# Start-up reorder in the GNN edge sort: digit preparation split between VectorE and GpSimd, PE count/rank/placement windows moved earlier

A Trainium2 kernel in raw Bass, reviewed for correctness before it was run.

## The reference

~~~python
import numpy as np
import jax
import jax.numpy as jnp
def _softmax(x, axis=-1):
    return jax.nn.softmax(x, axis=axis)
def _gelu(x):
    return jax.nn.gelu(x, approximate=True)
def _silu(x):
    return jax.nn.silu(x)
def _sigmoid(x):
    return jax.nn.sigmoid(x)
def _layernorm(x, axis=-1, eps=1e-05):
    m = jnp.mean(x, axis=axis, keepdims=True)
    v = jnp.var(x, axis=axis, keepdims=True)
    return (x - m) / jnp.sqrt(v + eps)
def _scatter_add(tgt, idx, src, axis=0):
    return tgt.at[idx].add(src)
def _segment_sum(src, seg, n):
    return jax.ops.segment_sum(src, seg, n)
kernel_name = 'mk_gnn_ffn_d1_gnn_r8_7a94a8'
def setup_inputs(seed: int=0):
    np.random.seed(seed)
    _w = jnp.asarray
    def _rec_inputs():
        import jax
        import jax.numpy as jnp
        _gk = jax.random.key(seed)
        x = -0.0003713 + 1 * jax.random.normal(jax.random.fold_in(_gk, 1), (6250, 256), jnp.float32)
        src = jax.random.randint(jax.random.fold_in(_gk, 2), (100000,), 0, 6250, jnp.int32)
        dst = jnp.minimum((6250 * jax.random.uniform(jax.random.fold_in(_gk, 3), (100000,)) ** 2.0).astype(jnp.int32), 49999)
        _o = jnp.argsort(dst, stable=True)
        src = src[_o]
        dst = dst[_o]
        return (x, src, dst)
    x, src, dst = _rec_inputs()
    def _L0_gnn_setup():
        import jax, jax.numpy as jnp
        import numpy as np
        N, E, D_IN, D_OUT = (6250, 200000, 256, 256)
        key = jax.random.key(seed)
        k1, k2, k3, k4, k5, k6 = jax.random.split(key, 6)
        x = jax.random.normal(k1, (N, D_IN), dtype=jnp.float32)
        edge_index = jax.random.randint(k2, (2, E), 0, N, dtype=jnp.int64)
        s = 1.0 / np.sqrt(D_IN)
        W1 = jax.random.uniform(k3, (D_OUT, D_IN), minval=-s, maxval=s, dtype=jnp.float32)
        b1 = jax.random.uniform(k4, (D_OUT,), minval=-s, maxval=s, dtype=jnp.float32)
        W2 = jax.random.uniform(k5, (D_OUT, D_IN), minval=-s, maxval=s, dtype=jnp.float32)
        b2 = jax.random.uniform(k6, (D_OUT,), minval=-s, maxval=s, dtype=jnp.float32)
        return {'x': x, 'W1': W1, 'b1': b1, 'W2': W2, 'b2': b2, 'edge_index': edge_index}
    _L0_gnn_all = _L0_gnn_setup()
    _L0_gnn_in = {k: v for k, v in _L0_gnn_all.items() if k in ('W1', 'b1', 'W2', 'b2')}
    del _L0_gnn_all
    def _L0_ffn_setup():
        import jax, jax.numpy as jnp
        import numpy as np
        B, S, D, H, E, K = (8, 1024, 256, 1024, 8, 2)
        key = jax.random.key(seed)
        ks = jax.random.split(key, 7)
        s_in = 1.0 / np.sqrt(D)
        s_hid = 1.0 / np.sqrt(H)
        return {'x': jax.random.normal(ks[0], (B, S, D), dtype=jnp.float32), 'Wg': jax.random.uniform(ks[1], (E, D), jnp.float32, -s_in, s_in), 'bg': jax.random.uniform(ks[2], (E,), jnp.float32, -s_in, s_in), 'W1': jax.random.uniform(ks[3], (E, H, D), jnp.float32, -s_in, s_in), 'b1': jax.random.uniform(ks[4], (E, H), jnp.float32, -s_in, s_in), 'W2': jax.random.uniform(ks[5], (E, D, H), jnp.float32, -s_hid, s_hid), 'b2': jax.random.uniform(ks[6], (E, D), jnp.float32, -s_hid, s_hid)}
    _L0_ffn_all = _L0_ffn_setup()
    _L0_ffn_in = {k: v for k, v in _L0_ffn_all.items() if k in ('Wg', 'bg', 'W1', 'b1', 'W2', 'b2')}
    del _L0_ffn_all
    return {'x': x, 'src': src, 'dst': dst, 'L0_gnn_W1': _L0_gnn_in['W1'], 'L0_gnn_b1': _L0_gnn_in['b1'], 'L0_gnn_W2': _L0_gnn_in['W2'], 'L0_gnn_b2': _L0_gnn_in['b2'], 'L0_ffn_Wg': _L0_ffn_in['Wg'], 'L0_ffn_bg': _L0_ffn_in['bg'], 'L0_ffn_W1': _L0_ffn_in['W1'], 'L0_ffn_b1': _L0_ffn_in['b1'], 'L0_ffn_W2': _L0_ffn_in['W2'], 'L0_ffn_b2': _L0_ffn_in['b2']}
def reference(x, src, dst, L0_gnn_W1, L0_gnn_b1, L0_gnn_W2, L0_gnn_b2, L0_ffn_Wg, L0_ffn_bg, L0_ffn_W1, L0_ffn_b1, L0_ffn_W2, L0_ffn_b2):
    import jax
    import jax.numpy as jnp
    def _L0_gnn_ref(x, W1, b1, W2, b2, edge_index):
        import jax, jax.numpy as jnp
        import numpy as np
        N, E, D_IN, D_OUT = (6250, 200000, 256, 256)
        dst = edge_index[0]
        nbr = edge_index[1]
        n = x.shape[0]
        agg = jax.ops.segment_sum(x[nbr], dst, num_segments=n)
        cnt = jax.ops.segment_sum(jnp.ones((nbr.shape[0],), x.dtype), dst, num_segments=n)
        mean = agg / jnp.maximum(cnt, 1.0)[:, None]
        return x @ W1.T + b1 + mean @ W2.T + b2
    def _L0_ffn_ref(x, Wg, bg, W1, b1, W2, b2):
        import jax, jax.numpy as jnp
        import numpy as np
        B, S, D, H, E, K = (8, 1024, 256, 1024, 8, 2)
        gate_scores = jnp.einsum('bsd,ed->bse', x, Wg) + bg
        topk_scores, topk_idx = jax.lax.top_k(gate_scores, K)
        topk_probs = jax.nn.softmax(topk_scores, axis=-1)
        combine = jnp.sum(topk_probs[..., None] * jax.nn.one_hot(topk_idx, E, dtype=x.dtype), axis=-2)
        out = jnp.zeros_like(x)
        for e in range(E):
            h = jax.nn.relu(jnp.einsum('bsd,hd->bsh', x, W1[e]) + b1[e])
            y = jnp.einsum('bsh,dh->bsd', h, W2[e]) + b2[e]
            out = out + combine[..., e:e + 1] * y
        return out
    edge_index = jnp.stack([src, dst])
    x = x + _L0_gnn_ref(_layernorm(x, axis=-1), L0_gnn_W1, L0_gnn_b1, L0_gnn_W2, L0_gnn_b2, edge_index)
    x = x + _L0_ffn_ref(_layernorm(x, axis=-1)[None], L0_ffn_Wg, L0_ffn_bg, L0_ffn_W1, L0_ffn_b1, L0_ffn_W2, L0_ffn_b2)[0]
    return x
_drawn_inputs = setup_inputs
def setup_inputs(seed=0):
    import zlib
    import numpy as np
    out = dict(_drawn_inputs(seed))
    spreads = {}
    factors = {'L0_ffn_b1': 6.405, 'L0_ffn_b2': 5.036}
    for name, (base, spread) in spreads.items():
        noise = np.random.default_rng([zlib.crc32(name.encode()), seed]).standard_normal(out[name].shape)
        drawn = base * np.exp(spread * noise) if base else spread * noise
        out[name] = jnp.asarray(drawn.astype(out[name].dtype))
    for name, factor in factors.items():
        out[name] = (out[name] * factor).astype(out[name].dtype)
    return out
~~~

## The kernel before

This version passed the check below.

Parts that the change does not touch are left out, as marked.

~~~python
from contextlib import ExitStack
import concourse.bass as bass
from concourse import mybir
ALU = mybir.AluOpType
ACT = mybir.ActivationFunctionType
AX = mybir.AxisListType
F32 = mybir.dt.float32
F16 = mybir.dt.float16
I32 = mybir.dt.int32
ENG = mybir.EngineType
P = 128
N = 6250
D = 256
DK = D // P
H = 1024
HB = H // P
E = 8
K = 2
EDGES = 100000
NT = -(-N // P)
TAIL = N - (NT - 1) * P
U = 7
NB = NT // U
NP = NT * P
W = D + 1
EPS = 1e-5
EP = 125
EC = EDGES // EP
COLS = [128, 176, 240, 256]
NG = len(COLS)
COL0 = [sum(COLS[:g]) for g in range(NG + 1)]
HALVES = 2
UNIT = HALVES * P
UNITS = [-(-EP * c // UNIT) for c in COLS]
UNIT0 = [sum(UNITS[:g]) for g in range(NG + 1)]
CH = [HALVES * u for u in UNITS]
SEGS = [-(-(u + NT - 1) // 8) * 8 for u in UNITS]
SEG0 = [sum(SEGS[:g]) for g in range(NG + 1)]
RUN = SEGS[0:NG - 1] + [UNITS[NG - 1] + NT - 1]
ALL = SEG0[NG - 1] + RUN[NG - 1]
CHMAX, UMAX, SMAX = max(CH), max(UNITS), max(SEGS)
COUNTS = 1023
assert SEG0[NG] <= COUNTS
RU = 8
BACK = 4
WIDE = 16
BW = NT + 1
TH = WIDE // 2 * BW
RT = [c // WIDE for c in COLS]
RT0 = [sum(RT[:g]) for g in range(NG + 1)]
OH0 = [2 * a for a in RT0]
PC = 8
BY_ACT = 4
FIRST_PLACED = (33, 50)
PT = [c // PC for c in COLS]
PT0 = [sum(PT[:g]) for g in range(NG + 1)]
OHB = 3
QUAD = 4
SEG_BANKS = (0, 1, 2, 3, 6, 7)
NPS = len(SEG_BANKS)
YB = 12
AHEAD = 10
BY_DVE = 4
LAG = 2
FAR = 4
PB = 3
def parts_of(span):
    a, b = 8 * span // 100, 42 * span // 100
    return (0, a), a + LAG + 1, (a + LAG + 2, b), b + LAG + 1, (b + LAG + 2, span - FAR + LAG)
COUNT, START, RANK, WHERE, PLACE = zip(*(parts_of(n - 16) for n in SEGS[0:NG - 1]))
TABLE = [(r[1] + 6, r[1] + 10, r[1] + 14, n - 15, n - 11, n - 7) for r, n in zip(RANK, SEGS)]
SELF = (4, 118)
PAIRS = -(-NT // 2)
STEPS = 2 * PAIRS + 4
def blocks_of(p):
    return range(2 * p, min(2 * p + 2, NT))
def added_in(t):
    return 2 * (t // 2) + 5
FIRST = UNITS[NG - 1] - 3
DRAIN = FIRST + NT + 18
TINY = 1e-30
assert SELF[1] + 4 <= FIRST
UE = U * E
CHUNK = [0, 14, 35, 42, 49]
NCH = len(CHUNK) - 1
LATE = 35
TC = 7
RX = 3
NA = 10
RING3 = SEG0[NG - 1] + FIRST
RANKED = 32
LATE_BESIDE = {0: range(35, 37), 1: range(37, 42), 2: range(42, 47), 3: range(47, 49)}
TAKEN = (3, 8)
# ... lines 94 to 97 left out
NOWHERE = 1 << 20
T = 128
TT = T // P
def most_blocks(n, buckets, size):
    return (n + buckets * (size - 1)) // size
TILES = most_blocks(K * N, E, T)
SLOTS = (TILES + TILES % 2) * T
SC = SLOTS // P
PAIRED = TILES // 2
COLS_E = K * NT
TX = -(-COLS_E // TC)
FB = CHUNK[1]
COLS_A = K * FB
TA = COLS_A // TC
SB = SC - NA
# ... lines 113 to 115 left out
class Count:
# ... lines 117 to 120 left out
    def up(self):
        self.k += 1
        return self.k
def share(window, total, k):
    a, b = window
    if not a <= k < b:
        return range(0)
    return range(total * (k - a) // (b - a), total * (k - a + 1) // (b - a))
def gnn_moe(nc, x, xt, src, dst, gw1t, gw2t, gb1, gb2, wgt, bg, w1, b1, w2, b2, out):
    ytab = nc.dram_tensor("ytab", [NP, D], F32, kind="Internal").ap()
    xtab = nc.dram_tensor("xtab", [NP + 1, D], F32, kind="Internal").ap()
    ptab = nc.dram_tensor("ptab", [K * NP, 1], F32, kind="Internal").ap()
    xtab_a = nc.dram_tensor("xtab_a", [FB * P + 1, D], F32, kind="Internal").ap()
    ptab_a = nc.dram_tensor("ptab_a", [COLS_A * P, 1], F32, kind="Internal").ap()
    with ExitStack() as ctx:
        def sb(name, shape, dt=F32):
            return ctx.enter_context(nc.sbuf_tensor(name, shape, dt))
        def sem(name):
            return ctx.enter_context(nc.semaphore(name))
        bank = [ctx.enter_context(nc.psum_tensor(f"bank{i}", [P, 512], F32)) for i in range(8)]
# ... lines 141 to 168 left out
        ROOM = 23100
# ... lines 170 to 235 left out
        XT = 4
# ... lines 237 to 272 left out
        gstage, sstage, pstage = (take(2 * TT, I32).rearrange("p (b n) -> p b n", b=2) for _ in range(3))
        weight = take(2 * TT).rearrange("p (b n) -> p b n", b=2)
        prob_rows = take(P)
        assert room[0] <= free_to, (room[0], free_to)
        w1b = agg[:, 0:2 * DK * H].rearrange("p (b k h) -> p b k h", b=2, k=DK)
        a = 2 * DK * H
        w2b = agg[:, a:a + 2 * HB * D].rearrange("p (b k d) -> p b k d", b=2, k=HB)
        a += 2 * HB * D
        b2b = agg[:, a:a + 2 * D].rearrange("p (b d) -> p b d", b=2)
        a += 2 * D
        b1b = agg[:, a:a + 2 * HB].rearrange("p (b k) -> p b k", b=2)
        a += 2 * HB
        xg = agg[:, a:a + 2 * TT * D].rearrange("p (b n d) -> p b n d", b=2, n=TT)
        FREED = -(-a // W)
        FREED_X = -(-(a + 2 * TT * D) // W)
        G = range(NG)
        s_const, s_tail0, s_clear, s_src, s_dst, s_w, s_w2t = (sem(n) for n in (
            "consts", "tail_zeroed", "sums_cleared", "src_in", "dst_in", "weights_in", "w2t_in"))
        s_x = [sem(f"x_in{i}") for i in range(NB)]
        s_sumx, s_lm, s_lma, s_sqx, s_std, s_rstd = (sem(n) for n in ("summed", "less_mean", "less_mean_by_act", "squared", "std", "rstd"))
        s_w2s, s_w2c = sem("w2_summed"), sem("w2_centred")
        s_mm, s_y = (sem(n) for n in ("linear_done", "y_copied"))
        s_xt = [sem(f"xt_in{i}") for i in range(NB)]
        s_yst = [sem(f"y_stored{b}") for b in range(3)]
        s_ones = sem("row_ones")
        s_v = sem("vector_steps")
        s_oho, s_ohf, s_s0 = (sem(n) for n in (
            "block_onehots", "block_onehots_used", "starts_ready"))
        s_ta, s_tb, s_ma, s_mb, s_c3, s_where = (sem(n) for n in (
            "ranks_a", "ranks_b", "picked_a", "picked_b", "starts_kept", "positions_ready"))
        s_q, s_c, s_vd, s_va, s_pt, s_ple = (sem(n) for n in (
            "onehots_q", "onehots_c", "scaled_by_vector", "scaled_by_scalar", "tile_placed", "group_placed"))
        s_ge, s_e1, s_unit, s_e3, s_low, s_rowtab, s_lane, s_e6, s_laneT, s_e8, s_tab = (sem(n) for n in (
            "steps_ready", "segment_blocks", "segment_units", "segment_bounds", "bounds_kept", "rows_listed",
            "lanes_listed", "lanes_turned", "lanesT_kept", "lanes_picked", "tables_ready"))
        s_row = [sem(f"rows_in{r}") for r in range(RU)]
        s_units, s_free, s_oh16, s_oh, s_agg, s_sum = (sem(n) for n in ("units_in", "units_free", "onehot16_ready", "onehot_ready", "segment_multiplied", "segment_summed"))
# ... lines 310 to 317 left out
        s_dif, s_exp = sem("difference"), sem("exp_done")
        s_tot, s_sums, s_qx, s_cx, s_qv, s_cv, s_px, s_pl = (sem(n) for n in (
            "totals_e", "totals_summed", "onehots_qx", "onehots_cx", "onehots_qv", "onehots_cv", "tile_placed_x", "placed_e"))
        s_gidx, s_route, s_kept = sem("gather_routed"), sem("routed"), sem("first_totals_kept")
        s_pass = sem("passed")
        s_gst, s_sst = sem("gather_staged"), sem("scatter_staged")
        s_g2, s_sc2 = [sem(f"tokens_in{b}") for b in (0, 1)], [sem(f"tokens_out{b}") for b in (0, 1)]
        s_w1, s_w2 = [sem(f"w1_in{b}") for b in (0, 1)], [sem(f"w2_in{b}") for b in (0, 1)]
        s_ft, s_fx, s_fh, s_fr, s_fy, s_fo = (sem(n) for n in (
            "ffn_transposed", "ffn_xT", "ffn_hidden", "ffn_relu", "ffn_out", "ffn_biased"))
        s_prob, s_pT, s_prow, s_ptab = (sem(n) for n in ("weights_ready", "weights_turned", "weight_rows", "weights_stored"))
        s_pst, s_pg, s_fb = sem("weights_staged"), [sem(f"weights_in{b}") for b in (0, 1)], sem("ffn_unweighted")
        s_out = sem("h_stored")
        xt_cols = xt.rearrange("(k p) n -> p k n", p=P)
        x_v = x[0:(NT - 1) * P, :].rearrange("(t p) d -> p t d", p=P)
        y_v = ytab.rearrange("(t p) d -> p t d", p=P)
        xt_v = xtab[1:NP + 1, :].rearrange("(t p) d -> t p d", p=P)
        xa_v = xtab_a[1:FB * P + 1, :].rearrange("(t p) d -> t p d", p=P)
        def row_of(t):
            return node[:, t, :]
        def tile_x(j):
            return (j * TC, 0, NA) if j < TA else ((j - TA) * TC, NA, SC)
        def hidden_bank(j, m):
            return bank[1 + (j * HB + m) % 3] if isinstance(j, int) and j < NA else bank[1 + m % 4]
        def out_bank(j, b):
            return bank[7] if isinstance(j, int) and j < NA else bank[5 + b]
        def loaded(eng, table, a, n, top_value):
            _, at = nc.values_load_multi_w_load_instructions(
                table[0:1, a:a + n], engines=[eng], min_val=0, max_val=top_value,
                skip_runtime_bounds_check_because="the table's own making bounds it")
            return at
        block = ctx.enter_context(nc.Block())
        @block.sync
        def _(sp):
            sp.dma_start(src_i[0:EP, :], src.rearrange("(p c) -> p c", p=EP)).then_inc(s_src, 16)
            sp.dma_start(dst_i[0:EP, :], dst.rearrange("(p c) -> p c", p=EP)).then_inc(s_dst, 16)
            def store_y(j):
                n = min(4, NT - 4 * j)
# ... lines 356 to 372 left out
            store_y(3)
            sp.dma_start(gb[:, 0], gb1.rearrange("(a n) -> a n", a=1).to_broadcast([P, D])).then_inc(s_w, 16)
            sp.dma_start(gb[:, 1], gb2.rearrange("(a n) -> a n", a=1).to_broadcast([P, D])).then_inc(s_w, 16)
            store_y(4)
            sp.dma_start(gate_w[:, :, :], wgt.rearrange("p (k e) -> p k e", e=E)).then_inc(s_w, 16)
            sp.dma_start(gate_b[:, :], bg.rearrange("(a n) -> a n", a=1).to_broadcast([P, E])).then_inc(s_w, 16)
            store_y(5)
            sp.dma_start(xtab[0:1, :], x[0:1, :]).then_inc(s_w, 16)
# ... lines 381 to 383 left out
            def free(v):
                g = max(g for g in G if UNIT0[g] <= v)
                k = v - UNIT0[g]
                if k % 16 == 0:
                    sp.wait_ge(s_tab, g + 1)
                    sp.sem_inc(s_pass)
                    done[:] = [n_segs & COUNTS for n_segs in loaded(ENG.SP, until[g % 2], k, min(16, UNITS[g] - k), 2 * SEG0[NG])]
                sp.wait_ge(s_agg, done[k % 16] if k < UNITS[g] - 1 else SEG0[g] + RUN[g])
                sp.sem_inc(s_free)
            done = []
            for v in range(UNIT0[NG]):
                sp.wait_ge(s_row[v % RU], 16 * HALVES * (v // RU + 1))
                sp.sem_inc(s_units)
                if v >= BACK:
                    free(v - BACK)
# ... lines 399 to 403 left out
            sp.wait_ge(s_texp, 1)
            def weights(j, b, first):
                e = sp.value_load(texp[0:1, bass.ds(j, 1)], min_val=0, max_val=E - 1)
                new = 1
                if not first:
                    new = e != sp.value_load(texp[0:1, bass.ds(j - 2, 1)], min_val=0, max_val=E - 1)
                    sp.wait_ge(s_fh, (j - 1) * HB)
                    sp.wait_ge(s_fr, (j - 1) * HB)
                    sp.sem_inc(s_pass)
                sp.dma_start(w1b[:, b].rearrange("p k h -> p (k h)"),
                             w1[bass.ds(e, 1)].rearrange("e p n -> (e p) n"), cond=new).then_inc(s_w1[b], 16)
                sp.dma_start(b1b[:, b], b1[bass.ds(e, 1)].rearrange("e p n -> (e p) n"), cond=new).then_inc(s_w1[b], 16)
                if not first:
                    sp.wait_ge(s_fo, j - 1)
                    sp.sem_inc(s_pass)
                sp.dma_start(w2b[:, b].rearrange("p k d -> p (k d)"),
                             w2[bass.ds(e, 1)].rearrange("e p n -> (e p) n"), cond=new).then_inc(s_w2[b], 16)
                sp.dma_start(b2b[:, b], b2[bass.ds(e, 1), :].to_broadcast([P, D]), cond=new).then_inc(s_w2[b], 16)
            for j in range(NA):
                weights(j, j % 2, j < 2)
# ... lines 424 to 434 left out
            sp.wait_ge(s_texp, 2)
            sp.sem_inc(s_pass)
            with sp.Fori(NA // 2, PAIRED) as i:
                for b in range(2):
# ... lines 439 to 444 left out
        def _(pool):
# ... lines 446 to 457 left out
            count_up(iota_c[:, :], [[1, 512]])
            count_up(lanes16[:, :], [[1, P]], 1)
            count_up(part[:, 0:1], [[1, 1]], 0, 1)
            count_up(part[:, 1:2], [[1, 1]], P, 1)
            count_up(part[:, 2:3], [[1, 1]], 1, 1)
            pool.wait_ge(s_const, 12)
            def triangle(tile, of, op, a, down_lanes):
                pool.affine_select(out=tile, in_=of, compare_op=op, fill=0.0, base=0,
                                   pattern=[[a, P]], channel_multiplier=down_lanes).then_inc(s_const, 1)
            triangle(ident[:, :], ones[:, :], ALU.is_equal, -1, 1)
            triangle(tri16[:, :], ones16[:, :], ALU.is_gt, 1, -1)
            triangle(rem16[:, :], ones16[:, :], ALU.is_ge, -1, 1)
            triangle(before[:, :], ones[:, :], ALU.is_gt, 1, -1)
            count_up(down[:, :], [[-1, E]], E)
            def means(i):
                at = slice(i * U, (i + 1) * U)
                pool.wait_ge(s_sumx, i + 1)
                pool.tensor_scalar(less_mean[:, at], total[:, at], -1.0 / D, None, ALU.mult).then_inc(s_lm, 1)
            def cleared(i):
                at = slice(i * U, (i + 1) * U)
                pool.wait_ge(s_mm, min((i + 1) * U + 1, NT))
                pool.memset(agg3[:, at, 0:D], 0.0).then_inc(s_clear, 1)
                pool.memset(agg3[:, at, D:W], TINY).then_inc(s_clear, 1)
            for i in range(BY_DVE):
                means(i)
            for i in range(NB):
                cleared(i)
            for b in range(3):
                pool.wait_ge(s_yst[b], 16 * (5 if b == 0 else 4))
            pool.memset(rows[:, :, :, D:W], 1.0).then_inc(s_ones, 1)
            for g in G:
                pool.wait_ge(s_rowtab, g + 1)
                for k in range(UNITS[g]):
                    v = UNIT0[g] + k
                    if v >= RU:
                        pool.wait_ge(s_free, v - RU + 1)
                    for h in range(HALVES):
                        c = HALVES * k + h
                        pool.indirect_dma_start(out=rows[:, v % RU, h, 0:D], out_offset=None, in_=ytab[:, :],
                                                in_offset=bass.IndirectOffsetOnAxis(ap=rowidx[g % 2][:, c:c + 1], axis=0)).then_inc(s_row[v % RU], 16)
            for u in range(U):
                pool.wait_ge(s_xa[u], 16 * (FB // U))
            pool.wait_ge(s_h, FREED_X)
            def fetch(j, b, wait):
                pool.wait_ge(s_gst, j + 1)
                if wait:
                    pool.wait_ge(s_ft, j - 1)
                pool.sem_inc(s_pass)
                table = xtab_a if isinstance(j, int) and j < NA else xtab
                for n in range(TT):
                    pool.indirect_dma_start(out=xg[:, b, n, :], out_offset=None, in_=table[:, :],
                                            in_offset=bass.IndirectOffsetOnAxis(ap=gstage[:, b, n:n + 1], axis=0)).then_inc(s_g2[b], 16)
            def fetch_weights(j, b):
                table = ptab_a if isinstance(j, int) and j < NA else ptab
                pool.wait_ge(s_pst, j + 1)
                pool.sem_inc(s_pass)
                for n in range(TT):
                    pool.indirect_dma_start(out=weight[:, b, n:n + 1], out_offset=None, in_=table[:, :],
                                            in_offset=bass.IndirectOffsetOnAxis(ap=pstage[:, b, n:n + 1], axis=0)).then_inc(s_pg[b], 16)
            def deliver(j, b, landed):
                pool.wait_ge(s_sst, j + 1)
                pool.wait_ge(s_fo, j + 1)
                if landed is not None:
                    pool.wait_ge(s_sc2[1 - b], 16 * TT * landed)
                pool.sem_inc(s_pass)
                for n in range(TT):
                    pool.indirect_dma_start(out=out[:, :], out_offset=bass.IndirectOffsetOnAxis(ap=sstage[:, b, n:n + 1], axis=0),
# ... lines 525 to 560 left out
        def _(act):
# ... lines 562 to 566 left out
            def squares(t):
                if t >= BY_DVE * U:
                    act.wait_ge(s_lma, t + 1 - BY_DVE * U)
                elif t % U == 0:
                    act.wait_ge(s_lm, t // U + 1)
# ... lines 572 to 589 left out
            def scaled_column(g, c):
# ... lines 591 to 596 left out
                at = slice(COL0[g] + c, COL0[g] + c + 1)
                act.activation(val[j % PB][0:EP, u, 0, :], ohq[j % PB][0:EP, u, :], ACT.Copy, scale=val1[0:EP, at]).then_inc(s_va, 1)
            for t in range(AHEAD):
                spread(t)
# ... lines 601 to 613 left out
            def turned_in(p):
# ... lines 615 to 617 left out
                n = min(2 * P, N - first)
                act.dma_start(turned2[:, p % 2, :, 0:n], xt_cols[:, :, first:first + n]).then_inc(s_xT1[p % 2], 16)
            def moment(t):
                act.wait_ge(s_h, t + 1)
# ... lines 622 to 772 left out
        def _(pe):
            pe.wait_ge(s_const, 15)
            def count_tile(s, t):
                j = OH0[s] + t
                pe.wait_ge(s_oho, j + 1)
                tile = oh[j % OHB]
                pe.matmul(rank_a[0:1, 0:TH], ones16[0:EP, 0:1], tile[0:EP, 0:TH], start=(t == 0), stop=(t == RT[s] - 1), skip_group_check=True)
                mm = pe.matmul(rank_b[0:1, 0:TH], ones16[0:EP, 0:1], tile[0:EP, TH:2 * TH], start=(t == 0), stop=(t == RT[s] - 1), skip_group_check=True)
                mm.then_inc(s_ohf, 1)
            def rank_part(s, t):
                last = t == RT[s]
                if t == 0:
                    pe.wait_ge(s_s0, s + 1)
# ... lines 786 to 788 left out
                    pe.matmul(rank_b[0:EP, 0:TH], ones[0:1, 0:EP], s0[0:1, 2 + TH:2 + 2 * TH], start=True, stop=False, skip_group_check=True)
                j = OH0[s] + RT[s] + t
                if not last:
                    pe.wait_ge(s_oho, j + 1)
                for half, (b, s_done, s_got) in enumerate(((rank_a, s_ta, s_ma), (rank_b, s_tb, s_mb))):
                    at = slice(half * TH, (half + 1) * TH)
                    if t > 0:
                        pe.wait_ge(s_got, RT0[s] + t)
# ... lines 797 to 838 left out
                mm.then_inc(s_e6, 1)
            def lanes_picked(s):
                pe.wait_ge(s_laneT, s + 1)
                for h in range(HALVES):
                    mm = pe.matmul(misc[:, h * SMAX:h * SMAX + SEGS[s]], laneT[0:UNITS[s], h, :], picked[0:UNITS[s], 0:SEGS[s]], start=True, stop=True, skip_group_check=True)
                mm.then_inc(s_e8, 1)
            def y_part(t):
                i, u = divmod(t, U)
                if t == 0:
                    pe.wait_ge(s_w2c, 1)
                if u == 0:
                    pe.wait_ge(s_xt[i], 16)
                if t >= 4:
                    pe.wait_ge(s_y, t - 3)
                for k in range(DK):
                    mm = pe.matmul(bank[t % 4][:, 0:D], xT[:, i, k, u * P:(u + 1) * P], gw[:, 1, k, :],
                                   start=(k == 0), stop=(k == DK - 1))
                mm.then_inc(s_mm, 1)
            pe.wait_ge(s_w2t, 16)
            for k in range(DK):
                mm = pe.matmul(bank[3][:, 0:D], ones[:, :], gw[:, 1, k, :], start=(k == 0), stop=(k == DK - 1))
            mm.then_inc(s_w2s, 1)
            for t in range(RT[0]):
                count_tile(0, t)
            for t in range(NT + 1):
                if t < NT:
                    y_part(t)
                for r in share((8, 32), RT[0] + 1, t):
                    rank_part(0, r)
                if t == 33:
                    segment_blocks(0)
                if t == 36:
                    segment_bounds(0)
                for c in share(FIRST_PLACED, COLS[0], t):
                    place(0, c)
            lanes_turned(0)
            lanes_picked(0)
            pe.wait_ge(s_ones, 1)
            pe.wait_ge(s_y, NT)
            def self_part(t):
                if t % 2 == 0 and t >= 4:
                    p = t // 2 - 2
                    if p == 0:
                        pe.wait_ge(s_w1c, 2)
                    pe.wait_ge(s_xT1[p % 2], 16 * (p // 2 + 1))
                    if p >= 2:
# ... lines 885 to 1003 left out
            def totals_of_all():
# ... lines 1005 to 1007 left out
                pe.matmul(bank[5][:, 0:NCH * E], ones[:, :], below[:, 0:NCH, :].rearrange("p i e -> p (i e)"), start=False, stop=True).then_inc(s_sums, 1)
            def turn(j, b, half, first):
                pe.wait_ge(s_g2[b], (half + 1) * 16 * TT)
                if not first:
# ... lines 1012 to 1016 left out
            def hidden(j, b, half):
                pe.wait_ge(s_fx, j + 1)
                pe.wait_ge(s_w1[b], (half + 1) * 32)
                for m in range(HB):
# ... lines 1021 to 1027 left out
                    mm.then_inc(s_fh, 1)
            def output(j, b, half, first):
                pe.wait_ge(s_w2[b], (half + 1) * 32)
                if first:
# ... lines 1032 to 1076 left out
        def _(v):
# ... lines 1078 to 1081 left out
            def begun(ins):
                ins.then_inc(s_v, 1)
                n_v.up()
            def settle():
                v.wait_ge(s_v, n_v.value())
            def pairs(a, u, n):
# ... lines 1088 to 1090 left out
            def in_pairs(a):
                return a.rearrange("p u (a r) -> p u a r", r=2)
            def block_onehots(s, t, again):
                j = OH0[s] + (RT[s] if again else 0) + t
                c = COL0[s] + t * WIDE
# ... lines 1096 to 1099 left out
            def starts(s):
                v.wait_ge(s_ohf, OH0[s] + RT[s])
                settle()
                for half, b in enumerate((rank_a, rank_b)):
# ... lines 1104 to 1129 left out
            def positions(s):
                C = COLS[s]
# ... lines 1132 to 1142 left out
            def place_tile(s, i):
# ... lines 1144 to 1156 left out
                c += COL0[s]
                v.tensor_tensor(in_pairs(val[j % PB][0:EP, :, 1, :]), in_pairs(ohq[j % PB][0:EP]), pairs(val2_2[0:EP, c:c + PC, :], PC, P), ALU.mult).then_inc(s_vd, 1)
            def segment_steps(s):
                v.wait_ge(s_c3, s + 1)
# ... lines 1161 to 1165 left out
                begun(v.tensor_scalar(step_b[0:NT, :], ones[0:NT, :], edge_b[0:NT, 1:2], None, ALU.mult))
                step(v.tensor_scalar(floor_i[0:NT, 1:2], floor_i[0:NT, 0:1], 8, None, ALU.logical_shift_right))
                step(v.tensor_scalar(floor_f[0:NT, 0:1], floor_i[0:NT, 1:2], float(UNITS[s] - 1), None, ALU.min))
                step(v.tensor_tensor(floor_f[0:NT, 1:2], floor_f[0:NT, 0:1], part[0:NT, 0:1], ALU.add))
                begun(v.tensor_scalar(ge_seg[0:NT, 0:SEGS[s]], iota_c[0:NT, 0:SEGS[s]], floor_f[0:NT, 1:2], None, ALU.is_ge))
                step(v.tensor_scalar(ge_unit[0:NT, 0:UNITS[s]], iota_c[0:NT, 0:UNITS[s]], floor_f[0:NT, 0:1], None, ALU.is_ge))
                v.sem_inc(s_ge)
            def segment_units(s):
                n, b, last = SEGS[s], s % 2, UNITS[s] - 1
# ... lines 1175 to 1180 left out
                step(v.tensor_tensor(unit[:, 0:n], iota_c[:, 1:n + 1], misc[:, 0:n], ALU.subtract))
                v.sem_inc(s_unit)
                begun(v.tensor_scalar(picked[0:UNITS[s], 0:n], unit[0:UNITS[s], 0:n], float(last), part[0:UNITS[s], 0:1], ALU.min, ALU.is_equal))
                step(v.tensor_scalar(unit_i[0:1, 0:n], unit[0:1, 0:n], float(last), float(UNIT0[s]), ALU.min, ALU.add))
                begun(v.tensor_scalar(need[b][0:1, 0:n // 2], unit_i[0:1, 0:n].rearrange("p (j a) -> p j a", a=2)[:, :, 1], 1, None, ALU.add))
                step(v.tensor_scalar(slot_t[0:1, 0:n], unit_i[0:1, 0:n], RU - 1, None, ALU.bitwise_and))
                begun(v.tensor_scalar(slot[b][0:1, 0:n], slot_t[0:1, 0:n], HALVES * W, None, ALU.mult))
            def segment_bounds(s):
# ... lines 1189 to 1191 left out
                step(v.scalar_tensor_tensor(out=high[:, 0:n], in0=unit[:, 0:n], scalar=-float(UNIT), in1=misc[:, SMAX:SMAX + n], op0=ALU.mult, op1=ALU.add))
                v.sem_inc(s_low)
            def rows_listed(s):
                m = CH[s]
                v.wait_ge(s_ple, s + 1)
                v.wait_ge(s_ohf, OH0[s + 1])
                settle()
                w = [got[k][:, 0:m] for k in range(4)]
                begun(v.tensor_scalar(w[0], placed[:, 0:m], -1.0, None, ALU.add))
                step(v.tensor_copy(w[1], placed[:, 256:256 + m]))
                begun(v.tensor_scalar(w[2], w[1], 7, None, ALU.logical_shift_right))
                step(v.tensor_scalar(w[3], w[1], P - 1, None, ALU.bitwise_and))
                begun(v.tensor_scalar(lane1[:, 0:m], w[3], 1.0, None, ALU.add))
                step(v.scalar_tensor_tensor(out=w[1], in0=w[0], scalar=8.0, in1=w[2], op0=ALU.mult, op1=ALU.add))
                v.sem_inc(s_lane)
                step(v.tensor_scalar(rowidx[s % 2][:, 0:m], w[1], 0.0, None, ALU.max))
                v.sem_inc(s_rowtab)
            def lanes_kept(s):
                v.wait_ge(s_e6, s + 1)
                v.tensor_copy(laneT[0:UNITS[s]].rearrange("p h q -> p (h q)"), misc[0:UNITS[s], 0:HALVES * P]).then_inc(s_laneT, 1)
            def lanes_of(s):
# ... lines 1213 to 1215 left out
                def doubled(a):
                    return a.rearrange("p (k r) -> p k r", r=1).to_broadcast([P, n, 2])
                for h in range(HALVES):
                    begun(v.scalar_tensor_tensor(out=at[h], in0=low[:, 0:n], scalar=part[:, h:h + 1], in1=misc[:, h * SMAX:h * SMAX + n],
                                                 op0=ALU.is_le, op1=ALU.mult))
                settle()
                for h in range(HALVES):
                    begun(v.scalar_tensor_tensor(out=lane2[s % 2][:, 0:n, h, :], in0=doubled(high[:, 0:n]), scalar=part[:, h:h + 1],
                                                 in1=doubled(at[h]), op0=ALU.is_gt, op1=ALU.mult))
                settle()
                v.sem_inc(s_tab)
            def sums(i):
                v.wait_ge(s_x[i], 16 if i < NB - 1 else 32)
                at = slice(i * U, (i + 1) * U)
                v.tensor_reduce(total[:, at], node[:, at, :], AX.X, ALU.add).then_inc(s_sumx, 1)
            def reciprocals(i):
                v.wait_ge(s_std, i + 1)
                v.reciprocal(rstd[:, i * U:(i + 1) * U], std[:, i * U:(i + 1) * U]).then_inc(s_rstd, 1)
            s_, d_, t_ = src_i[0:EP, :], dst_i[0:EP, :], tmp_i[0:EP, :]
            def twice(a, at):
                return a[:, at].rearrange("p (c r) -> p c r", r=1).to_broadcast([EP, at.stop - at.start, 2])
            first, rest = slice(0, COLS[0]), slice(COLS[0], EC)
            v.wait_ge(s_src, 16)
            v.wait_ge(s_const, 15)
            step(v.tensor_scalar(t_, s_, 7, None, ALU.logical_shift_right))
            step(v.tensor_copy(blk2[0:EP, first, :], twice(t_, first)))
            for t in range(3):
                block_onehots(0, t, False)
            sums(0)
            v.wait_ge(s_w2s, 1)
            v.scalar_tensor_tensor(out=gw[:, 1], in0=bank[3][:, 0:D].rearrange("p (a n) -> p a n", a=1).to_broadcast([P, DK, D]),
                                   scalar=-1.0 / D, in1=gw[:, 1], op0=ALU.mult, op1=ALU.add).then_inc(s_w2c, 1)
            for t in range(3, RT[0]):
                block_onehots(0, t, False)
            sums(1)
            starts(0)
            reciprocals(0)
            sums(2)
            step(v.tensor_copy(blk2[0:EP, rest, :], twice(t_, rest)))
            step(v.tensor_scalar(t_, s_, P - 1, None, ALU.bitwise_and))
            v.wait_ge(s_dst, 16)
            step(v.tensor_scalar(s_, d_, 7, 7, ALU.bitwise_and, ALU.logical_shift_left))
            step(v.tensor_tensor(val2_2[0:EP], twice(t_, slice(0, EC)), twice(s_, slice(0, EC)), ALU.add))
            sums(3)
            reciprocals(1)
            for t in range(RT[0] + 1):
                rank_slot(0, t)
                if t == 0:
                    step(v.tensor_scalar(t_, d_, 3, None, ALU.logical_shift_right))
                    step(v.tensor_scalar(val1[0:EP, :], t_, 1.0, None, ALU.add))
                    begun(v.tensor_copy(val1_2[0:EP], twice(val1[0:EP, :], first)))
                if t in (2, 4, 7):
                    reciprocals(2 + (2, 4, 7).index(t))
            positions(0)
            segment_steps(0)
            settle()
            reciprocals(5)
            for i in range(PT[0]):
                place_tile(0, i)
                if i == 1:
                    segment_units(0)
                if i == 6:
                    reciprocals(6)
                if i == 5:
                    segment_bounds(0)
            rows_listed(0)
            lanes_kept(0)
            lanes_of(0)
            v.wait_ge(s_w, 16 * 7)
            begun(v.tensor_tensor(gb[:, 0], gb[:, 0], gb[:, 1], ALU.add))
            def lane_onehots(q):
# ... lines 1287 to 1291 left out
                v.tensor_tensor(onehot16[q % 2].rearrange("p k (m r) -> p k m r", r=2),
                                lanes16[:, :].rearrange("p (a m r) -> p a m r", a=1, r=2).to_broadcast([P, m, P // 2, 2]),
                                lane2[g % 2][:, k:k + QUAD].rearrange("p k h (a r) -> p (k h) a r", a=1).to_broadcast([P, m, P // 2, 2]),
                                ALU.is_equal).then_inc(s_oh16, 1)
            def centred_weights():
                v.wait_ge(s_w1s, 1)
                v.scalar_tensor_tensor(out=gw[:, 0], in0=bank[5][:, 0:D].rearrange("p (a n) -> p a n", a=1).to_broadcast([P, DK, D]),
                                       scalar=-1.0 / D, in1=gw[:, 0], op0=ALU.mult, op1=ALU.add).then_inc(s_w1c, 1)
                v.scalar_tensor_tensor(out=gate_w[:, :, :], in0=bank[5][:, D:D + E].rearrange("p (a n) -> p a n", a=1).to_broadcast([P, DK, E]),
                                       scalar=-1.0 / D, in1=gate_w[:, :, :], op0=ALU.mult, op1=ALU.add).then_inc(s_w1c, 1)
            def self_steps(t):
# ... lines 1303 to 1308 left out
            def biased(i):
                v.wait_ge(s_add1, (i + 1) * U)
                a = node[:, i * U:(i + 1) * U, :]
                v.tensor_tensor(a, a, gb[:, 0:1, :].to_broadcast([P, U, D]), ALU.add).then_inc(s_bias, 1)
            def routing_constants():
                for a, b in zip(CHUNK, CHUNK[1:]):
                    begun(v.tensor_scalar(fresh_of[:, a * E:b * E].rearrange("p (e n) -> p e n", e=E),
                                          iota[:, 0:b - a].rearrange("p (a n) -> p a n", a=1).to_broadcast([P, E, b - a]), 1.0, None, ALU.min))
                begun(v.tensor_scalar(col2, iota[:, 0:COLS_E].rearrange("p (c r) -> p c r", r=1).to_broadcast([P, COLS_E, 2]), float(P), None, ALU.mult))
                begun(v.tensor_scalar(below[:, 0, :], iota[:, 0:E], 0.0, None, ALU.mult))
                begun(v.tensor_scalar(late, part[:, 0:1], float(TAIL), None, ALU.is_lt))
# ... lines 1320 to 1327 left out
            def spread_out(i):
                at = slice(i * U, (i + 1) * U)
                v.wait_ge(s_std2, i + 1)
                step(v.reciprocal(rstd[:, at], std[:, at]))
                v.tensor_tensor(less_mean_scaled[:, at], less_mean[:, at], rstd[:, at], ALU.mult).then_inc(s_rs2, 1)
            def each_expert(a, n):
                return a.rearrange("p (n a) -> p n a", a=1).to_broadcast([P, n, E])
            def each_node(a, n):
                return a.rearrange("p (a e) -> p a e", a=1).to_broadcast([P, n, E])
            def scores(i):
                at = slice(i * U, (i + 1) * U)
                v.wait_ge(s_gate, (i + 1) * U)
                ins = v.tensor_tensor(score[:, at], bank[6 + i % 2][:, 0:UE].rearrange("p (u e) -> p u e", e=E), each_expert(rstd[:, at], U), ALU.mult)
# ... lines 1341 to 1553 left out
            def probabilities():
# ... lines 1555 to 1559 left out
                v.sem_inc(s_prob)
            def copy_xT(j, b, first):
                v.wait_ge(s_ft, j + 1)
                if not first:
                    v.wait_ge(s_fh, (j - 1) * HB)
                v.tensor_copy(xgT[:, b].rearrange("p k n -> p (k n)"), bank[0][:, 0:DK * T]).then_inc(s_fx, 1)
            def copy_out(j, b, half, first):
                v.wait_ge(s_fy, j + 1)
                v.wait_ge(s_w2[b], (half + 1) * 32)
                if not first:
                    v.wait_ge(s_sc2[b], half * 16 * TT)
                v.tensor_tensor(ysb[:, b], out_bank(j, b)[:, 0:TT * D].rearrange("p (n d) -> p n d", d=D),
                                b2b[:, b:b + 1, :].to_broadcast([P, TT, D]), ALU.add).then_inc(s_fb, 1)
                v.wait_ge(s_fb, j + 1)
                v.wait_ge(s_pg[b], (half + 1) * 16 * TT)
# ... lines 1575 to 1615 left out
def kernel(**inputs):
# ... lines 1617 to 1632 left out
    args = [nc.dram_tensor(f"in_{k}", v.shape, mybir.dt.from_np(v.dtype), kind="ExternalInput").ap() for k, v in arrays.items()]
    o = nc.dram_tensor("out_0", (N, D), F32, kind="ExternalOutput").ap()
# ... lines 1635 to 1638 left out
~~~

## The change

The change shortens the prologue that sorts the first group of edges while the neighbour projection `y` is computed. VectorE now builds all eight block one-hots and the starts before the W2 centring, and PE counts them before its W2 column sum. Widening the edge digits into `val2_2` and `val1` moves to GpSimd behind two new semaphores, and one more block of row sums goes to ScalarE (`BY_DVE = 3`). With ranks ready sooner, the rank window becomes `(3, 27)` and placement of group 0 starts at trip 30 instead of 33.

~~~diff
--- before.py
+++ after.py
@@ -50,18 +50,18 @@
 RT0 = [sum(RT[:g]) for g in range(NG + 1)]
 OH0 = [2 * a for a in RT0]
 PC = 8
 BY_ACT = 4
-FIRST_PLACED = (33, 50)
+FIRST_PLACED = (30, 50)
 PT = [c // PC for c in COLS]
 PT0 = [sum(PT[:g]) for g in range(NG + 1)]
 OHB = 3
 QUAD = 4
 SEG_BANKS = (0, 1, 2, 3, 6, 7)
 NPS = len(SEG_BANKS)
 YB = 12
 AHEAD = 10
-BY_DVE = 4
+BY_DVE = 3
 LAG = 2
 FAR = 4
 PB = 3
 def parts_of(span):
@@ -287,8 +287,9 @@
         FREED_X = -(-(a + 2 * TT * D) // W)
         G = range(NG)
         s_const, s_tail0, s_clear, s_src, s_dst, s_w, s_w2t = (sem(n) for n in (
             "consts", "tail_zeroed", "sums_cleared", "src_in", "dst_in", "weights_in", "w2t_in"))
+        s_dig, s_ev = sem("edge_digits"), sem("edge_values")
         s_x = [sem(f"x_in{i}") for i in range(NB)]
         s_sumx, s_lm, s_lma, s_sqx, s_std, s_rstd = (sem(n) for n in ("summed", "less_mean", "less_mean_by_act", "squared", "std", "rstd"))
         s_w2s, s_w2c = sem("w2_summed"), sem("w2_centred")
         s_mm, s_y = (sem(n) for n in ("linear_done", "y_copied"))
@@ -332,8 +333,10 @@
         x_v = x[0:(NT - 1) * P, :].rearrange("(t p) d -> p t d", p=P)
         y_v = ytab.rearrange("(t p) d -> p t d", p=P)
         xt_v = xtab[1:NP + 1, :].rearrange("(t p) d -> t p d", p=P)
         xa_v = xtab_a[1:FB * P + 1, :].rearrange("(t p) d -> t p d", p=P)
+        def twice(a, at):
+            return a[:, at].rearrange("p (c r) -> p c r", r=1).to_broadcast([EP, at.stop - at.start, 2])
         def row_of(t):
             return node[:, t, :]
         def tile_x(j):
             return (j * TC, 0, NA) if j < TA else ((j - TA) * TC, NA, SC)
@@ -472,15 +475,22 @@
             def means(i):
                 at = slice(i * U, (i + 1) * U)
                 pool.wait_ge(s_sumx, i + 1)
                 pool.tensor_scalar(less_mean[:, at], total[:, at], -1.0 / D, None, ALU.mult).then_inc(s_lm, 1)
+            def edge_values():
+                pool.wait_ge(s_dig, 1)
+                pool.tensor_copy(val2_2[0:EP], twice(tmp_i[0:EP, :], slice(0, EC))).then_inc(s_ev, 1)
+                pool.wait_ge(s_dig, 2)
+                pool.tensor_scalar(val1[0:EP, :], dst_i[0:EP, :], 1.0, None, ALU.add).then_inc(s_ev, 1)
             def cleared(i):
                 at = slice(i * U, (i + 1) * U)
                 pool.wait_ge(s_mm, min((i + 1) * U + 1, NT))
                 pool.memset(agg3[:, at, 0:D], 0.0).then_inc(s_clear, 1)
                 pool.memset(agg3[:, at, D:W], TINY).then_inc(s_clear, 1)
             for i in range(BY_DVE):
                 means(i)
+                if i == 1:
+                    edge_values()
             for i in range(NB):
                 cleared(i)
             for b in range(3):
                 pool.wait_ge(s_yst[b], 16 * (5 if b == 0 else 4))
@@ -853,18 +863,18 @@
                 for k in range(DK):
                     mm = pe.matmul(bank[t % 4][:, 0:D], xT[:, i, k, u * P:(u + 1) * P], gw[:, 1, k, :],
                                    start=(k == 0), stop=(k == DK - 1))
                 mm.then_inc(s_mm, 1)
+            for t in range(RT[0]):
+                count_tile(0, t)
             pe.wait_ge(s_w2t, 16)
             for k in range(DK):
                 mm = pe.matmul(bank[3][:, 0:D], ones[:, :], gw[:, 1, k, :], start=(k == 0), stop=(k == DK - 1))
             mm.then_inc(s_w2s, 1)
-            for t in range(RT[0]):
-                count_tile(0, t)
             for t in range(NT + 1):
                 if t < NT:
                     y_part(t)
-                for r in share((8, 32), RT[0] + 1, t):
+                for r in share((3, 27), RT[0] + 1, t):
                     rank_part(0, r)
                 if t == 33:
                     segment_blocks(0)
                 if t == 36:
@@ -1231,42 +1241,39 @@
             def reciprocals(i):
                 v.wait_ge(s_std, i + 1)
                 v.reciprocal(rstd[:, i * U:(i + 1) * U], std[:, i * U:(i + 1) * U]).then_inc(s_rstd, 1)
             s_, d_, t_ = src_i[0:EP, :], dst_i[0:EP, :], tmp_i[0:EP, :]
-            def twice(a, at):
-                return a[:, at].rearrange("p (c r) -> p c r", r=1).to_broadcast([EP, at.stop - at.start, 2])
             first, rest = slice(0, COLS[0]), slice(COLS[0], EC)
             v.wait_ge(s_src, 16)
             v.wait_ge(s_const, 15)
             step(v.tensor_scalar(t_, s_, 7, None, ALU.logical_shift_right))
             step(v.tensor_copy(blk2[0:EP, first, :], twice(t_, first)))
-            for t in range(3):
+            for t in range(RT[0]):
                 block_onehots(0, t, False)
             sums(0)
+            starts(0)
             v.wait_ge(s_w2s, 1)
             v.scalar_tensor_tensor(out=gw[:, 1], in0=bank[3][:, 0:D].rearrange("p (a n) -> p a n", a=1).to_broadcast([P, DK, D]),
                                    scalar=-1.0 / D, in1=gw[:, 1], op0=ALU.mult, op1=ALU.add).then_inc(s_w2c, 1)
-            for t in range(3, RT[0]):
-                block_onehots(0, t, False)
             sums(1)
-            starts(0)
             reciprocals(0)
-            sums(2)
             step(v.tensor_copy(blk2[0:EP, rest, :], twice(t_, rest)))
-            step(v.tensor_scalar(t_, s_, P - 1, None, ALU.bitwise_and))
+            begun(v.tensor_scalar(t_, s_, P - 1, None, ALU.bitwise_and))
             v.wait_ge(s_dst, 16)
+            settle()
             step(v.tensor_scalar(s_, d_, 7, 7, ALU.bitwise_and, ALU.logical_shift_left))
-            step(v.tensor_tensor(val2_2[0:EP], twice(t_, slice(0, EC)), twice(s_, slice(0, EC)), ALU.add))
-            sums(3)
-            reciprocals(1)
+            step(v.tensor_tensor(t_, t_, s_, ALU.add))
+            v.sem_inc(s_dig)
+            step(v.tensor_scalar(d_, d_, 3, None, ALU.logical_shift_right))
+            v.sem_inc(s_dig)
             for t in range(RT[0] + 1):
                 rank_slot(0, t)
-                if t == 0:
-                    step(v.tensor_scalar(t_, d_, 3, None, ALU.logical_shift_right))
-                    step(v.tensor_scalar(val1[0:EP, :], t_, 1.0, None, ALU.add))
-                    begun(v.tensor_copy(val1_2[0:EP], twice(val1[0:EP, :], first)))
-                if t in (2, 4, 7):
-                    reciprocals(2 + (2, 4, 7).index(t))
+                if t == 1:
+                    sums(2)
+                if t in (1, 3, 5, 7):
+                    reciprocals(1 + (1, 3, 5, 7).index(t))
+            v.wait_ge(s_ev, 2)
+            begun(v.tensor_copy(val1_2[0:EP], twice(val1[0:EP, :], first)))
             positions(0)
             segment_steps(0)
             settle()
             reciprocals(5)
~~~

## The check

The check is the build for the chip, then a run in the instruction-level simulator with its race detector on. The run must end, and the outputs must be finite and agree with the reference within bounds. The ways it can end:

A. it passes
B. a data race: two accesses to the same memory (SBUF, PSUM or DRAM) that nothing orders, a PSUM bank conflict among them
C. a semaphore race: a wait that different increments can meet, or an increment or clear that is not ordered with a wait and can change what the wait sees
D. deadlock or hang: instructions wait on each other for ever, whether the build finds the cycle, the simulator stops, or the run times out
E. NaN or inf turns up in an output or on the way
F. wrong values: finite, but they differ from the reference by more than the check allows
G. a read of memory that was never written or still holds another tile's data, or an access out of bounds
H. the build refuses the kernel: no space, an operand or instruction that the hardware rules do not allow, or a check of the builder such as low-precision accumulation
I. the chip stops the program with an error

## The review, before the run

**1. PE against VectorE around `segment_blocks(0)` (least trusted).** The PE trip is: `y_part(t)`, rank parts, `if t == 33: segment_blocks(0)`, `if t == 36: segment_bounds(0)`, then `for c in share(FIRST_PLACED, COLS[0], t): place(0, c)`.

With the old window `(33, 50)`, `segment_blocks(0)` at trip 33 ran before the first placed column. With `(30, 50)` and 128 columns, the trips are:
- t=30: columns 0..5.
- t=31: columns 6..11.
- t=32: `range(128*2//20, 128*3//20)`, which is columns 12..18.
- t=33: `segment_blocks(0)`, then columns 19..24.

A VectorE tile holds `PC = 8` columns, so columns 16..18 belong to tile 2. VectorE runs `place_tile(0, i)` and `if i == 1: segment_units(0)`. Tile 2 is therefore built only after `segment_units(0)`.

`segment_units(0)` reads `misc[:, 0:n]`, which `segment_blocks(0)` on PE writes. It must wait on `s_e1` (its opening lines are not shown).
- PE at t=32 stops at `place(0, 16)`, because tile 2 has no `val`/one-hots.
- VectorE stops after tile 1, because `s_e1` is 0.
- PE would raise `s_e1` only at t=33.

Both queues are in order, so neither can move. The `PB = 3` ring does not help, because tile 2 is never issued.

`segment_bounds` is safe by itself. It is consumed after tile 5, and PE needs only columns 0..37 (tiles 0..4) before t=36.

**2. `reciprocals(5)` before the first tile.** VectorE runs it before `place_tile(0, 0)`. It needs `s_std` at 6, that is block 5 through tile 41. With `AHEAD = 10`, ScalarE probably does `spread(41)` in trip 31 of its copy loop, around `y_copy(31)`.

PE now wants columns 0..5 after `y_part(30)`, before `y_part(31)`. If ScalarE copies before it spreads, or scales columns 0..5 in its own trip 30, this is a second cycle. The old start at 33 left room. The hidden loop decides this one; item 1 does not depend on it.

**3. Rank window.** `share((3, 27), 9, t)` puts parts 0..8 at t = 5, 8, 10, 13, 16, 18, 21, 24, 26. `reciprocals(1..4)` at slots 1, 3, 5, 7 need spreads 13, 20, 27, 34, hence copies up to about 3, 10, 17, 24. PE reaches those trips with rank parts already served by VectorE. No cycle found.

**4. GpSimd hand-off.** `means(2)` now sits behind `edge_values()`, which waits for `s_dig` 1 and 2. VectorE raises both after `reciprocals(0)`, which needs only block 0. `sums(2)` follows at slot 1, before `reciprocals(1)`. No cycle.

`t_` and `d_` are final, through `step`, before each `sem_inc(s_dig)`. VectorE waits `s_ev >= 2` before it reads `val1`, and tiles come later, so readers of `val1` and `val2_2` are ordered. `begun(t_...)` is settled before `s_` is overwritten.

**5. Numerics.** Digits stay below 1024 and `d>>3` plus 1 stays at or below 782. Both are exact in fp16 and fp32. The in-place integer add is far below 2^24.

**6. Banks.** Count tiles use `rank_a`/`rank_b`; the W2 sum uses `bank[3]`. The old order already overlapped them, so they are distinct. `y_part(0)` still waits for `s_w2c`. The one-hot ring has three buffers; PE now drains it first and no longer waits on `s_w2t` there, so the eight straight `block_onehots` can finish.

**7. `BY_DVE`.** The visible users (`means`, `squares`) are parametric. Blocks 0..2 use `s_lm` and the rest use `s_lma`.

**8. Semaphores.** Two are added. There are 256 on the core (the Trainium skill's overview), of which some are reserved; the total is not fully visible, so overflow is only a small risk.

Chances: A 4%, B 2%, C 1%, D 90%, E 0.5%, F 1%, G 0.5%, H 1%, I 0%.
Forecast: D.

## The result

The version deadlocked.

~~~text
DeadlockException: Deadlock detected!
simulate(): machine quiescent with 23 timeline(s) still parked — deadlock:
  core 0 I-10440: parked on SemWait { wait: SyncWait { sync_type: semaphore, id: 148, ant_name: Some("onehots_c"), wait_mode: sem_ge_imm, wait_value: Some(1), wait_reg: None }, receive_overhead_ns: 12 }
  core 0 I-25855: parked on SemWait { wait: SyncWait { sync_type: semaphore, id: 120, ant_name: Some("std"), wait_mode: sem_ge_imm, wait_value: Some(6), wait_reg: None }, receive_overhead_ns: 7 }
  core 0 I-25856: parked on DeviceAcquire { device: Engine { engine: DVE, component: WAIT_STAGE }, role: OTHER, parts: DeviceParts { mask: 65535, mode: 0 } }
  core 0 I-25857: parked on DeviceAcquire { device: Engine { engine: DVE, component: WAIT_STAGE }, role: OTHER, parts: DeviceParts { mask: 65535, mode: 0 } }
  core 0 I-25859: parked on DeviceAcquire { device: Engine { engine: DVE, component: WAIT_STAGE }, role: OTHER, parts: DeviceParts { mask: 65535, mode: 0 } }
  core 0 I-25860: parked on DeviceAcquire { device: Engine { engine: DVE, component: WAIT_STAGE }, role: OTHER, parts: DeviceParts { mask: 65535, mode: 0 } }
  core 0 I-25861: parked on DeviceAcquire { device: Engine { engine: DVE, component: WAIT_STAGE }, role: OTHER, parts: DeviceParts { mask: 65535, mode: 0 } }
  core 0 I-25862: parked on DeviceAcquire { device: Engine { engine: DVE, component: WAIT_STAGE }, role: OTHER, parts: DeviceParts { mask: 65535, mode: 0 } }
  core 0 I-25864: parked on DeviceAcquire { device: Engine { engine: DVE, component: WAIT_STAGE }, role: OTHER, parts: DeviceParts { mask: 65535, mode: 0 } }
  core 0 I-25865: parked on DeviceAcquire { device: Engine { engine: DVE, component: WAIT_STAGE }, role: OTHER, parts: DeviceParts { mask: 65535, mode: 0 } }
  core 0 I-4115: parked on SemWait { wait: SyncWait { sync_type: semaphore, id: 124, ant_name: Some("linear_done"), wait_mode: sem_ge_imm, wait_value: Some(36), wait_reg: None }, receive_overhead_ns: 35 }
  core 0 I-4116: parked on DeviceAcquire { device: Engine { engine: Pool, component: WAIT_STAGE }, role: OTHER, parts: DeviceParts { mask: 65535, mode: 0 } }
  core 0 I-4118: parked on DeviceAcquire { device: Engine { engine: Pool, component: WAIT_STAGE }, role: OTHER, parts: DeviceParts { mask: 65535, mode: 0 } }
  core 0 I-4119: parked on DeviceAcquire { device: Engine { engine: Poo
~~~

## The repair

A later version passed the same check. Against the failing version:

~~~diff
--- before.py
+++ after.py
@@ -869,21 +869,21 @@
             pe.wait_ge(s_w2t, 16)
             for k in range(DK):
                 mm = pe.matmul(bank[3][:, 0:D], ones[:, :], gw[:, 1, k, :], start=(k == 0), stop=(k == DK - 1))
             mm.then_inc(s_w2s, 1)
             for t in range(NT + 1):
                 if t < NT:
                     y_part(t)
                 for r in share((3, 27), RT[0] + 1, t):
                     rank_part(0, r)
+                if t == 30:
+                    segment_blocks(0)
                 if t == 33:
-                    segment_blocks(0)
-                if t == 36:
                     segment_bounds(0)
                 for c in share(FIRST_PLACED, COLS[0], t):
                     place(0, c)
             lanes_turned(0)
             lanes_picked(0)
             pe.wait_ge(s_ones, 1)
             pe.wait_ge(s_y, NT)
             def self_part(t):
                 if t % 2 == 0 and t >= 4:
@@ -1270,24 +1270,25 @@
                 if t == 1:
                     sums(2)
                 if t in (1, 3, 5, 7):
                     reciprocals(1 + (1, 3, 5, 7).index(t))
             v.wait_ge(s_ev, 2)
             begun(v.tensor_copy(val1_2[0:EP], twice(val1[0:EP, :], first)))
             positions(0)
             segment_steps(0)
             settle()
-            reciprocals(5)
             for i in range(PT[0]):
                 place_tile(0, i)
                 if i == 1:
                     segment_units(0)
-                if i == 6:
+                if i == 2:
+                    reciprocals(5)
+                if i == 7:
                     reciprocals(6)
                 if i == 5:
                     segment_bounds(0)
             rows_listed(0)
             lanes_kept(0)
             lanes_of(0)
             v.wait_ge(s_w, 16 * 7)
             begun(v.tensor_tensor(gb[:, 0], gb[:, 0], gb[:, 1], ALU.add))
             def lane_onehots(q):
~~~

## Which parts matter

Each of these was run through the same check:

- only the part of the repair at lines 878 to 880 (from `if t == 33:`) of the failing version: deadlocked, as before
- only the part of the repair at lines 1279 to 1279 (from `reciprocals(5)`) of the failing version: deadlocked, as before
- only the part of the repair at lines 1284 to 1284 (from `if i == 6:`) of the failing version: deadlocked, as before
- the repair without its part at lines 878 to 880 (from `if t == 33:`) of the failing version: deadlocked, as before
- the repair without its part at lines 1279 to 1279 (from `reciprocals(5)`) of the failing version: deadlocked, as before
- the repair without its part at lines 1284 to 1284 (from `if i == 6:`) of the failing version: deadlocked, as before

## Why

**The fault.** `FIRST_PLACED = (30, 50)` lets placement start three trips earlier. Among the steps that kept their old positions are `reciprocals(5)` on VectorE ahead of the first placed tile, and `segment_blocks(0)` on PE at trip 33. Each closes a cycle between in-order queues.

**First cycle, the one in the message.**
- VectorE code order is `positions(0)`, `segment_steps(0)`, `settle()`, `reciprocals(5)`, then `place_tile(0, 0)`.
- `reciprocals(5)` executes `v.wait_ge(s_std, i + 1)` with value 6. The dump shows that wait on `std`, with later DVE instructions queued behind it at `WAIT_STAGE`.
- PE code order at trip 30 is `y_part(30)`, then `share((30, 50), 128, 30)`, which is columns 0 to 5.
- The parked wait for `onehots_c` at 1 fits the first of these columns. Its one-hots come from tile 0, which VectorE has not begun.
- GpSimd waits for `linear_done` at 36, which is `cleared(4)`: `min(5*7+1, 49)`. `cleared(3)` needed 29, so between 29 and 35 products had finished. PE held after `y_part(30)` gives 31, which fits.

The link that closes the ring is that `std` cannot reach 6 while ScalarE waits for the one-hots of tile 0. The ScalarE loop is left out, so this is inferred. The old version had `reciprocals(5)` in the same place and passed with the first column at trip 33, after 34 products.

**Second cycle, behind the first.** VectorE calls `segment_units(0)` after tile 1 and before tile 2; it reads `misc`, which `segment_blocks(0)` fills, as the name of `s_e1` ("segment_blocks") suggests; the wait itself is in lines left out. PE places columns 12 to 18 at trip 32, and column 16 is the first of tile 2 (`PC = 8`). `segment_blocks(0)` comes only at trip 33. The failing run never got this far, because PE was already waiting for the first one-hots.

**The repair.**
- Lines 878 to 880 put `segment_blocks(0)` at trip 30, ahead of column 0. Its body is left out; the VectorE result it should need is the one signalled by `s_ge`, which `segment_steps(0)` raises before any tile. This breaks the second cycle.
- Lines 1279 and 1284 together move `reciprocals(5)` to after tile 2. PE can then place columns 0 to 23, so it finishes `y_part(33)` before it needs tile 3 for column 24. That restores the 34 products of the old version; it is the move of `reciprocals(5)` behind the first tiles that breaks the first cycle.

The runs agree. The PE part alone still deadlocks, as the first cycle predicts. The repair without the PE part still deadlocks, as the second cycle predicts. The runs that split 1279 from 1284 either keep the early `reciprocals(5)` or delete the call altogether, so they say little about each line singly.

The repair is a cure, since it changes the order of the instructions and silences nothing. It keeps the earlier placement, `BY_DVE = 3`, the GpSimd hand-off with `s_dig` and `s_ev`, and the moved W2 sum, so none of these needed to change.

**Not settled.** No run separates `segment_bounds(0)` moving from trip 36 to 33. By count it was safe at 36, where columns 0 to 37 need tiles 0 to 4 and VectorE consumes the bounds only after tile 5.

No run separates `reciprocals(6)` moving from tile 6 to tile 7 either. With the new window, column 56 of tile 7 falls at trip 38, where the old window had trip 40. Waiting after tile 7 makes column 64 the blocker, again at trip 40. Whether trip 38 would hang is not shown. Restoring `FIRST_PLACED = (33, 50)` alone would probably also remove both cycles; not run.

## On a chip

The same hang should occur on a chip, because the cycle is made of semaphore waits in instruction queues that run in order and does not depend on timing. This rests on the code and on the Trainium skill's page "Debugging Trainium Hangs", which gives an unsatisfiable set of semaphore waits as a usual cause of a hang; no chip run is shown.

## The review in hindsight

The letter was right, and the review described both cycles. What decided it was listing the new columns per trip and setting them beside VectorE's tile order.

Its ranking was wrong for this run. Item 1 says "PE at t=32 stops at `place(0, 16)`, because tile 2 has no `val`/one-hots", which assumes that tiles 0 and 1 had been built. VectorE's code puts `reciprocals(5)` ahead of `place_tile(0, 0)`, so that wait had to be cleared before item 1 could be reached. The dump shows `onehots_c` at 1 and `std` at 6, which is item 2.

Item 2 named exactly this ring and left it open because the ScalarE loop is not printed; that was fair. The cycle of item 1 is real all the same: the repair without its PE part still deadlocked.

The review did not count `reciprocals(6)` after tile 6 against the new window, where PE would be held two trips earlier than before. No run shows whether that mattered.

## What to carry to other kernels

When one engine's step is moved earlier in its stream, list every wait that its partner engine passes before producing the data for that step, and check that each can be met with the first engine stopped at the new place. Count it in loop trips and tile numbers, including waits that reach back through a third engine. After finding one cycle, look for another behind it: here, breaking either one alone still deadlocked.
